# Pacing of the codebook gathers on the Pool queue, and a four-way split of the completion semaphore for one down-weight staging buffer

A Trainium2 kernel in raw Bass, reviewed for correctness before it was run.

## The reference

~~~python
import numpy as np
import jax
import jax.numpy as jnp
def _softmax(x, axis=-1):
    return jax.nn.softmax(x, axis=axis)
def _gelu(x):
    return jax.nn.gelu(x, approximate=True)
def _silu(x):
    return jax.nn.silu(x)
def _sigmoid(x):
    return jax.nn.sigmoid(x)
def _layernorm(x, axis=-1, eps=1e-05):
    m = jnp.mean(x, axis=axis, keepdims=True)
    v = jnp.var(x, axis=axis, keepdims=True)
    return (x - m) / jnp.sqrt(v + eps)
def _scatter_add(tgt, idx, src, axis=0):
    return tgt.at[idx].add(src)
def _segment_sum(src, seg, n):
    return jax.ops.segment_sum(src, seg, n)
kernel_name = 'mk_seq_postln_d1_jaxref_r8_d09523'
def setup_inputs(seed: int=0):
    np.random.seed(seed)
    _w = jnp.asarray
    def _L0_attn_setup():
        import jax, jax.numpy as jnp
        import numpy as np
        DEPTH, DIM, DFF, VOCAB = (4, 64, 256, 512)
        EPS = 1e-05
        def layernorm(x, w, b):
            mu = jnp.mean(x, axis=-1, keepdims=True)
            var = jnp.mean((x - mu) ** 2, axis=-1, keepdims=True)
            return (x - mu) * jax.lax.rsqrt(var + EPS) * w + b
        def sconv(x, phazor_c, last_conv_c):
            B, L, D = x.shape
            r = jnp.abs(phazor_c)
            p = jnp.tanh(r) * jnp.exp(1j * jnp.angle(phazor_c))
            prog = p[None, :] ** jnp.arange(L, dtype=jnp.float32)[:, None]
            filt_fft = jnp.fft.fft(prog, n=2 * L, axis=0)
            x_fft = jnp.fft.fft(x.astype(jnp.complex64), n=2 * L, axis=1)
            conv = jnp.fft.ifft(filt_fft[None] * x_fft, axis=1)[:, :L]
            conv = conv + last_conv_c[None, None, :] * prog[None] * p[None, None, :]
            return conv.real.astype(x.dtype)
        def _forward(x, Win, bin, ln1_w, ln1_b, phz_re, phz_im, lc_re, lc_im, sc_lin, ln2_w, ln2_b, W1, b1, W2, b2, lnl_w, lnl_b, Wout, bout):
            h = jnp.einsum('blv,dv->bld', x, Win) + bin
            def body(h, p):
                l1w, l1b, pr, pi, lr, li, scl, l2w, l2b, w1, b1_, w2, b2_ = p
                y = jax.nn.silu(layernorm(h, l1w, l1b))
                y = sconv(y, pr + 1j * pi, lr + 1j * li)
                h = h + y * scl
                y = layernorm(h, l2w, l2b)
                y = jax.nn.silu(jnp.einsum('bld,fd->blf', y, w1) + b1_)
                y = jnp.einsum('blf,df->bld', y, w2) + b2_
                return (h + y, None)
            xs = (ln1_w, ln1_b, phz_re, phz_im, lc_re, lc_im, sc_lin, ln2_w, ln2_b, W1, b1, W2, b2)
            h, _ = jax.lax.scan(body, h, xs)
            h = layernorm(h, lnl_w, lnl_b)
            return jnp.einsum('bld,vd->blv', h, Wout) + bout
        key = jax.random.key(seed)
        ks = jax.random.split(key, 20)
        f32 = jnp.float32
        inp = {}
        inp['x'] = jax.random.normal(ks[0], (2, 512, VOCAB), dtype=f32)
        inp['Win'] = jax.random.normal(ks[1], (DIM, VOCAB), dtype=f32) * VOCAB ** (-0.5)
        inp['bin'] = jnp.zeros((DIM,), f32)
        inp['ln1_w'] = jnp.ones((DEPTH, DIM), f32)
        inp['ln1_b'] = jnp.zeros((DEPTH, DIM), f32)
        ang = 2 * np.pi * jnp.arange(DIM, dtype=f32) / DIM
        mag = jnp.abs(jax.random.normal(ks[2], (DEPTH, DIM), dtype=f32))
        inp['phz_re'] = mag * jnp.cos(ang)[None]
        inp['phz_im'] = mag * jnp.sin(ang)[None]
        inp['lc_re'] = jax.random.normal(ks[3], (DEPTH, DIM), dtype=f32)
        inp['lc_im'] = jax.random.normal(ks[4], (DEPTH, DIM), dtype=f32)
        inp['sc_lin'] = jnp.ones((DEPTH, DIM), f32)
        inp['ln2_w'] = jnp.ones((DEPTH, DIM), f32)
        inp['ln2_b'] = jnp.zeros((DEPTH, DIM), f32)
        inp['W1'] = jax.random.normal(ks[5], (DEPTH, DFF, DIM), dtype=f32) * DIM ** (-0.5)
        inp['b1'] = jnp.zeros((DEPTH, DFF), f32)
        inp['W2'] = jax.random.normal(ks[6], (DEPTH, DIM, DFF), dtype=f32) * DFF ** (-0.5)
        inp['b2'] = jnp.zeros((DEPTH, DIM), f32)
        inp['lnl_w'] = jnp.ones((DIM,), f32)
        inp['lnl_b'] = jnp.zeros((DIM,), f32)
        inp['Wout'] = jax.random.normal(ks[7], (VOCAB, DIM), dtype=f32) * DIM ** (-0.5)
        inp['bout'] = jnp.zeros((VOCAB,), f32)
        return inp
    _L0_attn_in = _L0_attn_setup()
    def _L0_ffn_setup():
        import jax, jax.numpy as jnp
        import numpy as np
        H = 512
        I = 1376
        CS = 8
        CB = 8192
        def _dequant(codebook, idx):
            return codebook[idx].reshape(idx.shape[0], -1)
        key = jax.random.key(seed)
        k0, k1, k2, k3, k4 = jax.random.split(key, 5)
        x = jax.random.normal(k0, (4, 256, H), dtype=jnp.float32)
        codebook = jax.random.normal(k1, (CB, CS), dtype=jnp.float32)
        idx_gate = jax.random.randint(k2, (I, H // CS), 0, CB, dtype=jnp.int32)
        idx_up = jax.random.randint(k3, (I, H // CS), 0, CB, dtype=jnp.int32)
        idx_down = jax.random.randint(k4, (H, I // CS), 0, CB, dtype=jnp.int32)
        return {'x': x, 'codebook': codebook, 'idx_gate': idx_gate, 'idx_up': idx_up, 'idx_down': idx_down}
    _L0_ffn_in = _L0_ffn_setup()
    _d = {'L0_attn_x': _L0_attn_in['x'], 'L0_attn_Win': _L0_attn_in['Win'], 'L0_attn_bin': _L0_attn_in['bin'], 'L0_attn_ln1_w': _L0_attn_in['ln1_w'], 'L0_attn_ln1_b': _L0_attn_in['ln1_b'], 'L0_attn_phz_re': _L0_attn_in['phz_re'], 'L0_attn_phz_im': _L0_attn_in['phz_im'], 'L0_attn_lc_re': _L0_attn_in['lc_re'], 'L0_attn_lc_im': _L0_attn_in['lc_im'], 'L0_attn_sc_lin': _L0_attn_in['sc_lin'], 'L0_attn_ln2_w': _L0_attn_in['ln2_w'], 'L0_attn_ln2_b': _L0_attn_in['ln2_b'], 'L0_attn_W1': _L0_attn_in['W1'], 'L0_attn_b1': _L0_attn_in['b1'], 'L0_attn_W2': _L0_attn_in['W2'], 'L0_attn_b2': _L0_attn_in['b2'], 'L0_attn_lnl_w': _L0_attn_in['lnl_w'], 'L0_attn_lnl_b': _L0_attn_in['lnl_b'], 'L0_attn_Wout': _L0_attn_in['Wout'], 'L0_attn_bout': _L0_attn_in['bout'], 'L0_ffn_codebook': _L0_ffn_in['codebook'], 'L0_ffn_idx_gate': _L0_ffn_in['idx_gate'], 'L0_ffn_idx_up': _L0_ffn_in['idx_up'], 'L0_ffn_idx_down': _L0_ffn_in['idx_down']}
    _x0 = _d['L0_attn_x']
    _d['L0_attn_x'] = jax.random.normal(jax.random.fold_in(jax.random.key(seed), 1), (1, 2048, 512), dtype=_x0.dtype)
    del _x0
    return _d
def reference(L0_attn_x, L0_attn_Win, L0_attn_bin, L0_attn_ln1_w, L0_attn_ln1_b, L0_attn_phz_re, L0_attn_phz_im, L0_attn_lc_re, L0_attn_lc_im, L0_attn_sc_lin, L0_attn_ln2_w, L0_attn_ln2_b, L0_attn_W1, L0_attn_b1, L0_attn_W2, L0_attn_b2, L0_attn_lnl_w, L0_attn_lnl_b, L0_attn_Wout, L0_attn_bout, L0_ffn_codebook, L0_ffn_idx_gate, L0_ffn_idx_up, L0_ffn_idx_down):
    def _L0_attn_ref(x, Win, bin, ln1_w, ln1_b, phz_re, phz_im, lc_re, lc_im, sc_lin, ln2_w, ln2_b, W1, b1, W2, b2, lnl_w, lnl_b, Wout, bout):
        import jax, jax.numpy as jnp
        import numpy as np
        DEPTH, DIM, DFF, VOCAB = (4, 64, 256, 512)
        EPS = 1e-05
        def layernorm(x, w, b):
            mu = jnp.mean(x, axis=-1, keepdims=True)
            var = jnp.mean((x - mu) ** 2, axis=-1, keepdims=True)
            return (x - mu) * jax.lax.rsqrt(var + EPS) * w + b
        def sconv(x, phazor_c, last_conv_c):
            B, L, D = x.shape
            r = jnp.abs(phazor_c)
            p = jnp.tanh(r) * jnp.exp(1j * jnp.angle(phazor_c))
            prog = p[None, :] ** jnp.arange(L, dtype=jnp.float32)[:, None]
            filt_fft = jnp.fft.fft(prog, n=2 * L, axis=0)
            x_fft = jnp.fft.fft(x.astype(jnp.complex64), n=2 * L, axis=1)
            conv = jnp.fft.ifft(filt_fft[None] * x_fft, axis=1)[:, :L]
            conv = conv + last_conv_c[None, None, :] * prog[None] * p[None, None, :]
            return conv.real.astype(x.dtype)
        def _forward(x, Win, bin, ln1_w, ln1_b, phz_re, phz_im, lc_re, lc_im, sc_lin, ln2_w, ln2_b, W1, b1, W2, b2, lnl_w, lnl_b, Wout, bout):
            h = jnp.einsum('blv,dv->bld', x, Win) + bin
            def body(h, p):
                l1w, l1b, pr, pi, lr, li, scl, l2w, l2b, w1, b1_, w2, b2_ = p
                y = jax.nn.silu(layernorm(h, l1w, l1b))
                y = sconv(y, pr + 1j * pi, lr + 1j * li)
                h = h + y * scl
                y = layernorm(h, l2w, l2b)
                y = jax.nn.silu(jnp.einsum('bld,fd->blf', y, w1) + b1_)
                y = jnp.einsum('blf,df->bld', y, w2) + b2_
                return (h + y, None)
            xs = (ln1_w, ln1_b, phz_re, phz_im, lc_re, lc_im, sc_lin, ln2_w, ln2_b, W1, b1, W2, b2)
            h, _ = jax.lax.scan(body, h, xs)
            h = layernorm(h, lnl_w, lnl_b)
            return jnp.einsum('bld,vd->blv', h, Wout) + bout
        return _forward(x, Win, bin, ln1_w, ln1_b, phz_re, phz_im, lc_re, lc_im, sc_lin, ln2_w, ln2_b, W1, b1, W2, b2, lnl_w, lnl_b, Wout, bout)
    def _L0_ffn_ref(x, codebook, idx_gate, idx_up, idx_down):
        import jax, jax.numpy as jnp
        import numpy as np
        H = 512
        I = 1376
        CS = 8
        CB = 8192
        def _dequant(codebook, idx):
            return codebook[idx].reshape(idx.shape[0], -1)
        Wg = _dequant(codebook, idx_gate)
        Wu = _dequant(codebook, idx_up)
        Wd = _dequant(codebook, idx_down)
        g = jnp.einsum('bsh,ih->bsi', x, Wg)
        u = jnp.einsum('bsh,ih->bsi', x, Wu)
        h = jax.nn.silu(g) * u
        return jnp.einsum('bsi,hi->bsh', h, Wd)
    x = L0_attn_x
    x = _layernorm(x + _L0_attn_ref(x, L0_attn_Win, L0_attn_bin, L0_attn_ln1_w, L0_attn_ln1_b, L0_attn_phz_re, L0_attn_phz_im, L0_attn_lc_re, L0_attn_lc_im, L0_attn_sc_lin, L0_attn_ln2_w, L0_attn_ln2_b, L0_attn_W1, L0_attn_b1, L0_attn_W2, L0_attn_b2, L0_attn_lnl_w, L0_attn_lnl_b, L0_attn_Wout, L0_attn_bout), axis=-1)
    x = _layernorm(x + _L0_ffn_ref(x, L0_ffn_codebook, L0_ffn_idx_gate, L0_ffn_idx_up, L0_ffn_idx_down), axis=-1)
    return x
_drawn_inputs = setup_inputs
def setup_inputs(seed=0):
    import zlib
    import numpy as np
    out = dict(_drawn_inputs(seed))
    spreads = {'L0_attn_bin': (0.0, 0.1),
     'L0_attn_ln1_w': (1.0, 0.2),
     'L0_attn_ln1_b': (0.0, 0.1),
     'L0_attn_sc_lin': (1.0, 0.2),
     'L0_attn_ln2_w': (1.0, 0.2),
     'L0_attn_ln2_b': (0.0, 0.1),
     'L0_attn_b1': (0.0, 0.1),
     'L0_attn_b2': (0.0, 0.1),
     'L0_attn_lnl_w': (1.0, 0.2),
     'L0_attn_lnl_b': (0.0, 0.1),
     'L0_attn_bout': (0.0, 0.1)}
    factors = {'L0_attn_lc_re': 6.355, 'L0_attn_lc_im': 4.905}
    for name, (base, spread) in spreads.items():
        noise = np.random.default_rng([zlib.crc32(name.encode()), seed]).standard_normal(out[name].shape)
        drawn = base * np.exp(spread * noise) if base else spread * noise
        out[name] = jnp.asarray(drawn.astype(out[name].dtype))
    for name, factor in factors.items():
        out[name] = (out[name] * factor).astype(out[name].dtype)
    return out
~~~

## The kernel before

This version passed the check below.

Parts that the change does not touch are left out, as marked.

~~~python
from contextlib import ExitStack
import numpy as np
import concourse.bass as bass
from concourse import mybir
F32 = mybir.dt.float32
F32R = mybir.dt.float32r
I32 = mybir.dt.int32
U16 = mybir.dt.uint16
ALU = mybir.AluOpType
ACT = mybir.ActivationFunctionType
P = 128
EPS = 1e-5
TINY = 1e-30
LN1_W, LN1_B, SC_LIN, LN2_W, LN2_B, B2, PHZ_RE, PHZ_IM, LC_RE, LC_IM, B1 = range(11)
PER_LAYER = 12
COS_C, SIN_C, DECAY, STATE0, B1P = 12, 13, 14, 15, 16
LAYER_COLS = 18
def build(nc, a, out):
    L, D = a["L0_attn_ln1_w"].shape
    T, V = a["L0_attn_x"].shape[1:]
    FF = a["L0_attn_W1"].shape[1]
    CB, CS = a["L0_ffn_codebook"].shape
    INNER = a["L0_ffn_idx_gate"].shape[0]
    C = 512
    NC = T // C
    NT = T // P
    TPC = C // P
    KT = V // P
    FK = FF // P
    FULL = INNER // P
    REST = INNER - FULL * P
    JG = V // CS
    JD = P // CS
    JH = JG // 2
    JP = JG + JH
    GROUPS = JP // JD
    QUADS = JP // 4
    TILES = FULL + 1
    PICKED = TILES - 1
    LOW = 512
    LT = LOW // P
    HIGH = CB // LOW
    SHARES = (6, 4)
    TURN_DOWN = (8, 6)
    FIRST_DOWN = 8
    EXTRA = 16
    JE = JP - EXTRA
    AHEAD = 4
    NL = L * PER_LAYER
    LNL_W, LNL_B, BIN, ROWS = NL, NL + 1, NL + 2, NL + 3
    x_in = a["L0_attn_x"][0].rearrange("(t p) v -> p t v", p=P)
    y_out = out[0].rearrange("(t p) v -> p t v", p=P)
    ctx = ExitStack()
    attn_ctx = ExitStack()
    parts = nc.dram_tensor("index_parts", (PICKED + 1, 2, JP, P), U16).ap()
    with ctx:
        def sb(name, shape, dt=F32, where=ctx):
            return where.enter_context(nc.sbuf_tensor(name, shape, dt))
        def sem(name):
            return ctx.enter_context(nc.semaphore(name))
        bank = [ctx.enter_context(nc.psum_tensor(f"bank{i}", [P, 512], F32)) for i in range(8)]
        x = sb("x", [P, NT, V])
        x1t_hi = sb("x1t_hi", [P, KT, T], F32R)
        ident = sb("ident", [P, P])
        stage_gate = [sb(f"stage_gate{b}", [P, V // 2]) for b in range(2)]
        stage_down = [sb(f"stage_down{b}", [P, KT, P]) for b in range(2)]
        idx_gate = [sb(f"idx_gate{b}", [P, JH], I32) for b in range(2)]
        idx_down = [sb(f"idx_down{b}", [P, KT, JD], I32) for b in range(2)]
        stage_more = sb("stage_more", [P, JE * CS])
        idx_more = sb("idx_more", [P, JE], I32)
        stats = sb("stats", [P, NT, 6])
        mv = sb("mv", [P, NT, 2])
        rstd = sb("rstd", [P, NT])
        shift = sb("shift", [P, NT])
        warm = sb("warm", [P, 1])
        eps = sb("eps", [P, 1])
        book = [sb(f"book{p}", [P, LT, CS * HIGH], F32R) for p in range(2)]
        adder = sb("adder", [P, 2 * P - CS], F32R)
        low_of = sb("low_of", [P, LT])
        high_of = sb("high_of", [P, 1])
        with attn_ctx:
            def at(name, shape, dt=F32):
                return sb(name, shape, dt, attn_ctx)
            sq = at("sq", [P, NC, C])
            rs = at("rs", [P, NC, C])
            xn = at("xn", [P, NC, C])
            g = at("g", [P, NC, C])
            h = at("h", [D, T])
            ff = at("ff", [P, NC, FK, C])
            hn = at("hn", [D + 1, T])
            woutt = at("woutt", [D + 1, V])
            book_in = at("book_in", [P, HIGH, LT, CS])
            adder_in = at("adder_in", [P, 2 * P - CS])
            iota_low = at("iota_low", [P, LT], I32)
            iota_m = at("iota_m", [P, 1], I32)
            parts_t = at("parts_t", [JP, PICKED + 1, 2, P], U16)
            rows = at("rows", [ROWS, P])
            cols = at("cols", [P, L, LAYER_COLS])
            last_cols = at("last_cols", [P, 3])
            lay = at("lay", [P, LAYER_COLS])
            tab = at("tab", [P, L, C])
            tab_l = at("tab_l", [P, C])
            cosp = at("cosp", [P, L, 10])
            sinp = at("sinp", [P, L, 10])
            small = at("small", [P, 12, L])
            sgn = at("sgn", [P, 1])
            perm = at("perm", [P, P])
            dup_ident = at("dup_ident", [P, D])
            centre = at("centre", [D, P])
            mean_p = at("mean_p", [P, P])
            mean_d = at("mean_d", [D, P])
            turn = at("turn", [P, P])
            turn_a = at("turn_a", [P, P])
            scale_add = at("scale_add", [P, D])
            w1_in = at("w1_in", [P, L * FK, D])
            w2_in = at("w2_in", [D, L, FF])
            win_in = at("win_in", [D, V])
            wout_in = at("wout_in", [P, KT, D])
            w1t_all = at("w1t_all", [D, L, FF])
            w2t_all = at("w2t_all", [P, L, FK, D])
            w1t = at("w1t", [D, FF])
            w2t = at("w2t", [P, FK, D])
            wint = at("wint", [P, KT, D])
            bout_row = at("bout_row", [1, V])
        xt, tabq, tmp = ff, g, xn
        high_f, low_f = (b[:, :, :].rearrange("p c n -> p (c n)")[:, 0:(PICKED + 1) * JP] for b in (sq, rs))
        high_i, low_i = (b[:, :, :].bitcast(I32).rearrange("p c n -> p (c n)")[:, 0:(PICKED + 1) * JP] for b in (sq, rs))
        picked_idx = high_i.rearrange("p (k j) -> p k j", k=PICKED + 1)
        x1t_lo = sb("x1t_lo", [P, KT, T], F32R)
        wg = [sb(f"wg{b}", [P, 2, KT, P], F32R) for b in range(2)]
        wu = [sb(f"wu{b}", [P, 2, KT, P], F32R) for b in range(2)]
        wd = [sb(f"wd{b}", [P, 2, V], F32R) for b in range(2)]
        prod = sb("prod", [P, 2, C])
        act_hi = sb("act_hi", [P, 2, T], F32R)
        act_lo = sb("act_lo", [P, 2, T], F32R)
        one_hot = [sb(f"one_hot{b}", [P, LT, 4 * P], F32R) for b in range(2)]
        chosen = [sb(f"chosen{b}", [P, 2, 4 * P], F32R) for b in range(2)]
        bc = [sb(f"bc{b}", [P, 2, 4 * P], U16) for b in range(4)]
        sem_names = """gate_index_in0 gate_index_in1 down_index_in0 down_index_in1 gate_in0 gate_in1 down_in0 down_in1
            x_in0 x_in1 x_in2 x_in3 rows_in w_in bout_in consts_made masks_made turned_w turned_x x_kept h_made bout_made
            cols_made phase_sqrt phase_tanh q_made mag_made link b1_sum b1_made layer_cols w_copied
            centred squared averaged rooted normed silu_made rotated scanned damped mixed h_mid normed2
            spread ff_made ff_back last_normed attn_out x_added aggregated rstd_made shift_made warmed x1_made x1_turned x1_hi x1_lo
            turned_stage w_hi w_lo gate_made up_made gate_silu product act_hi_made act_lo_made
            down_made down_added out_normed stored h_sum book_in idx_in idx_cleared idx_split parts_turned
            parts_kept parts_out bc_in0 bc_in1 bc_in2 bc_in3 one_hot_made candidates chosen_made more_in idx_more_in more_turned more_hi more_lo summed picked_kept iotas_made book_made w_kept eps_made means_made bout_sum
            stage_claimed spread_claimed rows_claimed lay_kept turn_begun turned_back stats_made""".split()
        s = {n: sem(n) for n in sem_names}
        ROW_DMAS = 10 + FK + 3
        def quads_before(n, slot):
            return slot if n is None else n * QUADS + slot + EXTRA // 4
        block = ctx.enter_context(nc.Block())
        @block.sync
        def _(sp):
            ig, iu = a["L0_ffn_idx_gate"], a["L0_ffn_idx_up"]
            idn = a["L0_ffn_idx_down"].rearrange("(q p) j -> p q j", p=P)
            last = FULL * P
            def gate_index(b, k, waited):
                if waited is not None:
                    sp.wait_ge(s[f"gate_in{b}"], waited * (16 * JH))
                    sp.sem_inc(s["rows_claimed"], 1)
                sp.dma_start(idx_gate[b][:, :], ig[bass.ds(k * P, P), JH:JG]).then_inc(s[f"gate_index_in{b}"], 16)
            def down_index(b, k, waited):
                if waited is not None:
                    sp.wait_ge(s[f"down_in{b}"], waited * (16 * KT * JD))
                    sp.sem_inc(s["rows_claimed"], 1)
                sp.dma_start(idx_down[b][:, :, :], idn[:, :, bass.ds(k * JD, JD)]).then_inc(s[f"down_index_in{b}"], 16)
            def spread_parts(n, slots):
                for slot in slots:
                    sp.wait_ge(s["chosen_made"], quads_before(n, slot) - 3)
                    sp.sem_inc(s["spread_claimed"], 1)
                    src = parts[bass.ds(n, 1), :, 4 * slot:4 * slot + 4, :].rearrange("o m j p -> o m (j p)").to_broadcast([P, 2, 4 * P])
                    sp.dma_start(bc[slot % 4][:, :, :], src).then_inc(s[f"bc_in{slot % 4}"], 16)
            sp.dma_start(idx_more[:, 0:JG], iu[0:P, :]).then_inc(s["idx_more_in"], 16)
            sp.dma_start(idx_more[:, JG:JE], ig[0:P, 0:JH - EXTRA]).then_inc(s["idx_more_in"], 16)
            per_layer = ["L0_attn_ln1_w", "L0_attn_ln1_b", "L0_attn_sc_lin", "L0_attn_ln2_w", "L0_attn_ln2_b", "L0_attn_b2",
                         "L0_attn_phz_re", "L0_attn_phz_im", "L0_attn_lc_re", "L0_attn_lc_im"]
            for n, name in enumerate(per_layer):
                sp.dma_start(rows[n:NL:PER_LAYER, :].rearrange("l (o d) -> l o d", o=2),
                             a[name].rearrange("l (o d) -> l o d", o=1).to_broadcast([L, 2, D])).then_inc(s["rows_in"], 16)
            for k in range(FK):
                sp.dma_start(rows[B1 + k:NL:PER_LAYER, :], a["L0_attn_b1"][:, k * P:(k + 1) * P]).then_inc(s["rows_in"], 16)
            for n, name in ((LNL_W, "L0_attn_lnl_w"), (LNL_B, "L0_attn_lnl_b"), (BIN, "L0_attn_bin")):
                sp.dma_start(rows[n:n + 1, :].rearrange("r (o d) -> r o d", o=2),
                             a[name].rearrange("(r o d) -> r o d", r=1, o=1).to_broadcast([1, 2, D])).then_inc(s["rows_in"], 16)
            sp.dma_start(picked_idx[:, 0:PICKED - 1, 0:JG], iu[P:last, :].rearrange("(k p) j -> p k j", p=P)).then_inc(s["idx_in"], 16)
            sp.dma_start(picked_idx[:, 0:PICKED - 1, JG:JP], ig[P:last, 0:JH].rearrange("(k p) j -> p k j", p=P)).then_inc(s["idx_in"], 16)
            for b in range(2):
                gate_index(b, b, None)
                down_index(b, b, None)
            sp.wait_ge(s["idx_cleared"], 2)
            sp.dma_start(picked_idx[:, PICKED, 0:EXTRA], ig[0:P, JH - EXTRA:JH]).then_inc(s["idx_in"], 16)
            sp.dma_start(picked_idx[0:REST, PICKED - 1, 0:JG], iu[last:INNER, :]).then_inc(s["idx_in"], 16)
            sp.dma_start(picked_idx[0:REST, PICKED - 1, JG:JP], ig[last:INNER, 0:JH]).then_inc(s["idx_in"], 16)
            for half in range(2):
                sp.dma_start(book_in[:, 8 * half:8 * half + 8, :, :],
                             a["L0_ffn_codebook"][half * CB // 2:(half + 1) * CB // 2, :].rearrange("(h k p) e -> p h k e", k=LT, p=P)
                             ).then_inc(s["book_in"], 16)
            for k in range(PICKED + 1):
                sp.wait_ge(s["parts_kept"], k + 1)
                sp.dma_start(parts[k].rearrange("m j p -> j m p"), parts_t[:, k, :, :]).then_inc(s["parts_out"], 16)
            sp.wait_ge(s["parts_out"], 16 * (PICKED + 1))
            sp.wait_ge(s["last_normed"], NC)
            for slot in range(EXTRA // 4):
                src = parts[PICKED:PICKED + 1, :, 4 * slot:4 * slot + 4, :].rearrange("o m j p -> o m (j p)").to_broadcast([P, 2, 4 * P])
                sp.dma_start(bc[slot % 4][:, :, :], src).then_inc(s[f"bc_in{slot % 4}"], 16)
            with sp.Fori(0, FULL // 2 - 1) as i:
                for b in range(2):
                    turned = TURN_DOWN[b] + 5
                    spread_parts(2 * i + b, range(4))
                    gate_index(b, 2 * i + 2 + b, i + 1)
                    spread_parts(2 * i + b, range(4, turned))
                    down_index(b, 2 * i + 2 + b, i + 1)
                    spread_parts(2 * i + b, range(turned, QUADS))
            spread_parts(PICKED - 2, range(4))
            sp.wait_ge(s["gate_in0"], (FULL // 2) * (16 * JH))
            sp.dma_start(idx_gate[0][0:REST, :], ig[last:INNER, JH:JG]).then_inc(s["gate_index_in0"], 16)
            spread_parts(PICKED - 2, range(4, TURN_DOWN[0] + 5))
            sp.wait_ge(s["down_in0"], (FULL // 2) * (16 * KT * JD))
            sp.dma_start(idx_down[0][:, :, 0:REST // CS], idn[:, :, FULL * JD:]).then_inc(s["down_index_in0"], 16)
            spread_parts(PICKED - 2, range(TURN_DOWN[0] + 5, QUADS))
            spread_parts(PICKED - 1, range(QUADS))
            for t in range(NT):
                sp.wait_ge(s["out_normed"], t + 1)
                sp.dma_start(y_out[:, t, :], x[:, t, :]).then_inc(s["stored"], 16)
            sp.wait_ge(s["stored"], 16 * NT)
        @block.gpsimd
        def _(pool):
            pool.memset(ident[:, :], 0.0).then_inc(s["consts_made"], 1)
            pool.memset(perm[:, :], 0.0).then_inc(s["consts_made"], 1)
            pool.memset(dup_ident[:, :], 0.0).then_inc(s["consts_made"], 1)
            pool.wait_ge(s["consts_made"], 3)
            pool.affine_select(out=ident[:, :], in_=ident[:, :], compare_op=ALU.not_equal, fill=1.0, base=0,
                               pattern=[[-1, P]], channel_multiplier=1).then_inc(s["masks_made"], 1)
            for base, m in ((-D, perm), (D, perm), (0, dup_ident), (-D, dup_ident)):
                if base == D or (base == -D and m is dup_ident):
                    pool.wait_ge(s["masks_made"], 2 if m is perm else 4)
                pool.affine_select(out=m[:, :], in_=m[:, :], compare_op=ALU.not_equal, fill=1.0, base=base,
                                   pattern=[[-1, m.shape[1]]], channel_multiplier=1).then_inc(s["masks_made"], 1)
            pool.memset(adder_in[:, :], 0.0).then_inc(s["consts_made"], 1)
            pool.wait_ge(s["consts_made"], 4)
            block8 = adder_in[:, P - CS:P]
            pool.memset(block8, 1.0).then_inc(s["consts_made"], 1)
            pool.iota(iota_low[:, :], pattern=[[P, LT]], base=0, channel_multiplier=1).then_inc(s["iotas_made"], 1)
            pool.iota(iota_m[:, :], pattern=[[0, 1]], base=0, channel_multiplier=1).then_inc(s["iotas_made"], 1)
            pool.wait_ge(s["consts_made"], 5)
            pool.affine_select(out=block8, in_=block8, compare_op=ALU.is_ge, fill=0.0, base=0,
                               pattern=[[-HIGH, CS]], channel_multiplier=1).then_inc(s["masks_made"], 1)
            pool.wait_ge(s["masks_made"], 6)
            pool.affine_select(out=block8, in_=block8, compare_op=ALU.is_ge, fill=0.0, base=HIGH - 1,
                               pattern=[[HIGH, CS]], channel_multiplier=-1).then_inc(s["masks_made"], 1)
            def gather(dst, idx, sm):
                pool.indirect_dma_start(dst, None, a["L0_ffn_codebook"],
                                        bass.IndirectOffsetOnAxis(ap=idx, axis=0)).then_inc(sm, 16)
            def gather_gate(b, n):
                for j in range(JH):
                    gather(stage_gate[b][0:n, j * CS:(j + 1) * CS], idx_gate[b][0:n, j:j + 1], s[f"gate_in{b}"])
            def gather_down(b, jd):
                for q in range(KT):
                    for j in range(jd):
                        gather(stage_down[b][:, q, j * CS:(j + 1) * CS], idx_down[b][:, q, j:j + 1], s[f"down_in{b}"])
            def may_gather(index_in, arrived, turned):
                pool.wait_ge(s[index_in], arrived)
                pool.wait_ge(s["turned_stage"], turned)
                pool.sem_inc(s["stage_claimed"], 1)
            pool.wait_ge(s["idx_more_in"], 32)
            for j in range(JE):
                gather(stage_more[:, j * CS:(j + 1) * CS], idx_more[:, j:j + 1], s["more_in"])
            with pool.Fori(0, FULL // 2) as i:
                for b in range(2):
                    k = 2 * i + b
                    k = 2 * i + b
                    may_gather(f"gate_index_in{b}", i * 16 + 16, 2 * k - 3 + AHEAD)
                    gather_gate(b, P)
                    may_gather(f"down_index_in{b}", i * 16 + 16, 2 * k - 2 + AHEAD)
                    gather_down(b, JD)
            may_gather("gate_index_in0", (FULL // 2) * 16 + 16, 2 * FULL - 3 + AHEAD)
            gather_gate(0, REST)
            may_gather("down_index_in0", (FULL // 2) * 16 + 16, 2 * FULL - 2 + AHEAD)
            gather_down(0, REST // CS)
        @block.scalar
        def _(act):
            def load_x(c):
                act.dma_start(x[:, c * TPC:(c + 1) * TPC, :], x_in[:, c * TPC:(c + 1) * TPC, :]).then_inc(s[f"x_in{c}"], 16)
            load_x(0)
            act.dma_start(win_in[:, :], a["L0_attn_Win"]).then_inc(s["w_in"], 16)
            act.dma_start(w1_in[:, :, :], a["L0_attn_W1"].rearrange("l (k p) d -> p (l k) d", p=P)).then_inc(s["w_in"], 16)
            act.dma_start(w2_in[:, :, :], a["L0_attn_W2"].rearrange("l d f -> d l f")).then_inc(s["w_in"], 16)
            act.dma_start(wout_in[:, :, :], a["L0_attn_Wout"].rearrange("(k p) d -> p k d", p=P)).then_inc(s["w_in"], 16)
            act.dma_start(bout_row[:, :], a["L0_attn_bout"].rearrange("(o v) -> o v", o=1)).then_inc(s["bout_in"], 16)
            for c in range(1, NC):
                load_x(c)
            def keep_x(t):
                act.wait_ge(s["turned_x"], t + 1)
                c = t // TPC
                if c >= 2:
                    act.wait_ge(s["h_sum"], c - 1)
                act.activation(xt[:, c % 2 * 2:c % 2 * 2 + 2, :, (t % TPC) * P:(t % TPC + 1) * P],
                               bank[4 + t % 4][:, :].rearrange("p (a b n) -> p a b n", a=2, b=2), ACT.Copy).then_inc(s["x_kept"], 1)
            def keep_h(c):
                act.wait_ge(s["h_sum"], c + 1)
                act.activation(h[:, c * C:(c + 1) * C], bank[c][0:D, :], ACT.Identity, bias=last_cols[0:D, 2:3]).then_inc(s["h_made"], 1)
            for t in range(TPC):
                keep_x(t)
            act.wait_ge(s["q_made"], 1)
            act.activation(small[:, 8, :], small[:, 7, :], ACT.Sqrt).then_inc(s["phase_sqrt"], 1)
            for t in range(TPC, 2 * TPC):
                keep_x(t)
            act.wait_ge(s["mag_made"], 1)
            act.activation(cols[:, :, DECAY], small[:, 9, :], ACT.Tanh).then_inc(s["phase_tanh"], 1)
            act.wait_ge(s["cols_made"], 1)
            keep_h(0)
# ... lines 313 to 321 left out
            def root(dst, src):
                return act.activation(dst, src, ACT.Abs_reciprocal_sqrt, bias=eps[0:dst.shape[0], :])
            act.sem_inc(s["warmed"], AHEAD)
            act.wait_ge(s["eps_made"], 1)
            with act.Fori(0, L) as l:
# ... lines 327 to 376 left out
            def keep_picked(b, n, g):
                act.wait_ge(s["summed"], quads_before(n, 4 * g + 4))
                w, q = (wu[b], g) if g < KT else (wg[b], g - KT)
                act.activation(w[:, :, q, :], bank[3][:, 0:2 * P].rearrange("p (m n) -> p m n", m=2), ACT.Copy).then_inc(s["picked_kept"], 1)
            def gate_hi(b, k, n):
# ... lines 382 to 391 left out
            def product_hi(b, k, n, c):
                act.wait_ge(s["product"], NC * k + c + 1 + AHEAD)
                act.activation(act_hi[0:n, b, c * C:(c + 1) * C], prod[0:n, c % 2, :], ACT.Copy).then_inc(s["act_hi_made"], 1)
            act.sem_inc(s["picked_kept"], AHEAD - 1)
            act.sem_inc(s["gate_silu"], AHEAD)
            act.wait_ge(s["more_turned"], 1)
            act.activation(wu[0][:, 0, :, :], bank[1][:, :].rearrange("p (k n) -> p k n", k=KT), ACT.Copy).then_inc(s["more_hi"], 1)
# ... lines 399 to 401 left out
            act.activation(wg[0][:, :, 1, :], bank[3][:, 0:2 * P].rearrange("p (m n) -> p m n", m=2), ACT.Copy).then_inc(s["picked_kept"], 1)
            with act.Fori(0, FULL // 2) as i:
                for b in range(2):
                    k = 2 * i + b
# ... lines 406 to 419 left out
            def out_roots(c):
                act.wait_ge(s["aggregated"], NT + (c + 1) * TPC)
                tiles = slice(c * TPC, (c + 1) * TPC)
                root(rstd[:, tiles], mv[:, tiles, 1:2].rearrange("p t o -> p (t o)")).then_inc(s["rstd_made"], 1)
            gate_hi(0, FULL, REST)
            for c in range(NC):
                silu(0, FULL, REST, c)
                product_hi(0, FULL, REST, c)
                if c == 0:
                    down_hi(0, FULL, REST)
                if c == NC - 2:
                    out_roots(0)
# ... lines 432 to 437 left out
        def _(pe):
            def mm(dst, lhs, rhs, start=True, stop=True):
                return pe.matmul(dst, lhs, rhs, start=start, stop=stop)
            pe.sem_inc(s["turned_stage"], AHEAD)
            pe.wait_ge(s["masks_made"], 1)
            pe.wait_ge(s["rows_in"], 16 * ROW_DMAS)
# ... lines 444 to 494 left out
            for k in range(PICKED + 1):
                if k < 4:
                    pe.wait_ge(s["x_kept"], NT)
                else:
                    pe.wait_ge(s["parts_kept"], k - 3)
                for m, part in enumerate((low_f, high_f)):
                    last = pe.transpose(bank[4 + k % 4][0:JP, m * P:(m + 1) * P], part[:, k * JP:(k + 1) * JP], ident[:, :])
                last.then_inc(s["parts_turned"], 1)
            pe.wait_ge(s["parts_kept"], PICKED + 1)
# ... lines 504 to 537 left out
                pe.wait_ge(s["h_made"], L * NC + c + 1)
                mm(bank[c][:, :], centre[:, :], h[:, c * C:(c + 1) * C]).then_inc(s["centred"], 1)
            for c in range(NC):
                pe.wait_ge(s["squared"], L * 2 * NC + c + 1)
                mm(bank[4 + c][:, :], mean_d[:, :], sq[0:D, c, :]).then_inc(s["averaged"], 1)
            def turn_x1(t):
                pe.wait_ge(s["x1_made"], t + 1)
                if t >= 4:
                    pe.wait_ge(s["x1_lo"], t - 3)
                for k in range(KT):
                    last = pe.transpose(bank[4 + t % 4][:, k * P:(k + 1) * P], x[:, t, k * P:(k + 1) * P], ident[:, :])
                last.then_inc(s["x1_turned"], 1)
            pe.wait_ge(s["last_normed"], NC)
            for t in range(NT + 3):
                if t < NT:
                    if t >= 4:
                        pe.wait_ge(s["x_added"], t - 3)
                    mm(bank[t % 4][:, :], hn[:, t * P:(t + 1) * P], woutt[:, :]).then_inc(s["attn_out"], 1)
                if t >= 3:
                    turn_x1(t - 3)
            def exact3(dst, w, v, start, stop):
                mm(dst, w[0], v[0], start, False)
                mm(dst, w[0], v[1], False, False)
                return mm(dst, w[1], v[0], False, stop)
            def candidates(n, slot):
                done = quads_before(n, slot)
                pe.wait_ge(s["one_hot_made"], done + 1)
                if n is not None or slot >= 2:
                    pe.wait_ge(s["chosen_made"], done - 1)
                for m in range(2):
                    for q in range(LT):
                        last = mm(bank[4 + 2 * (slot % 2) + m][:, :], book[m][:, q, :], one_hot[slot % 2][:, q, :], q == 0, q == LT - 1)
                last.then_inc(s["candidates"], 1)
            def add_up(n, slot):
                pe.wait_ge(s["chosen_made"], quads_before(n, slot) + 1)
                if n is not None and slot % 4 == 0:
                    pe.wait_ge(s["picked_kept"], n * GROUPS + slot // 4 + AHEAD)
                for jj in range(4):
                    j = slot % 4 * 4 + jj
                    last = mm(bank[3][:, 0:2 * P].rearrange("p (m n) -> p m n", m=2), adder[:, P - CS - CS * j:2 * P - CS - CS * j],
                              chosen[slot % 2][:, :, jj * P:(jj + 1) * P], j == 0, j == JD - 1)
                last.then_inc(s["summed"], 1)
            def turn_gate(b, i, k, n):
                pe.wait_ge(s["gate_silu"], NC * k + AHEAD)
                pe.wait_ge(s[f"gate_in{b}"], i * (16 * JH) + 16 * JH)
                for q in range(2):
                    last = pe.transpose(bank[0][:, q * P:q * P + n], stage_gate[b][0:n, q * P:(q + 1) * P], ident[0:n, 0:n])
                last.then_inc(s["turned_stage"], 1)
            def turn_down(b, i, n):
                if b == 0:
                    pe.wait_ge(s["down_added"], NT * i + AHEAD)
                pe.wait_ge(s[f"down_in{b}"], i * (16 * KT * JD) + 16 * KT * (n // CS))
                for q in range(KT):
                    last = pe.transpose(bank[2][0:n, q * P:(q + 1) * P], stage_down[b][:, q, 0:n], ident[:, :])
                last.then_inc(s["turned_stage"], 1)
            def hidden(b, k, n, c, share, shares):
                tok = slice(c * C, (c + 1) * C)
                count = 2 * KT * 3
                for m in range(share * count // shares, (share + 1) * count // shares):
                    is_up, (q, part) = m // (KT * 3), divmod(m % (KT * 3), 3)
                    first, last = m % (KT * 3) == 0, m % (KT * 3) == KT * 3 - 1
                    w, dst, made, read = (wu[b], 1, "up_made", "product") if is_up else (wg[b], 0, "gate_made", "gate_silu")
                    if m == 0 and c == 0:
                        pe.wait_ge(s["picked_kept"], k * GROUPS + AHEAD)
                        pe.wait_ge(s["w_hi"], 2 * k + 1)
                        pe.wait_ge(s["w_lo"], 2 * k + 1)
                    if first:
                        pe.wait_ge(s[read], NC * k + c + AHEAD)
                    done = mm(bank[dst][0:n, :], w[:, part // 2, q, 0:n], (x1t_hi, x1t_lo, x1t_hi)[part][:, q, tok], first, last)
                    if last:
                        done.then_inc(s[made], 1)
            def down(i, k, n, tiles, t, banks):
                if t == 0:
                    pe.wait_ge(s["w_hi"], 2 * k + 2)
                    pe.wait_ge(s["w_lo"], 2 * k + 2)
                if t % TPC == 0:
                    pe.wait_ge(s["act_hi_made"], NC * k + t // TPC + 1)
                    pe.wait_ge(s["act_lo_made"], NC * k + t // TPC + 1 + AHEAD)
                if t >= len(banks):
                    pe.wait_ge(s["down_added"], NT * i + t + 1 - len(banks) + AHEAD)
                tok = slice(t * P, (t + 1) * P)
                for b in range(tiles):
                    last = exact3(bank[banks[t % len(banks)]][:, :], (act_hi[0:n, b, tok], act_lo[0:n, b, tok]),
                                  (wd[b][0:n, 0, :], wd[b][0:n, 1, :]), b == 0, b == tiles - 1)
                last.then_inc(s["down_made"], 1)
            pe.wait_ge(s["x_added"], NT)
            pe.wait_ge(s["more_in"], 16 * JE)
            for dst, first, count in ((1, 0, KT), (2, KT, 1)):
                for q in range(count):
                    last = pe.transpose(bank[dst][:, q * P:(q + 1) * P], stage_more[:, (first + q) * P:(first + q + 1) * P], ident[:, :])
                last.then_inc(s["more_turned"], 1)
            for slot in range(EXTRA // 4 + 1):
                if slot < 2:
                    pe.wait_ge(s["x1_lo"], NT - 2 + 2 * slot)
                if slot < EXTRA // 4:
                    candidates(None, slot)
                if slot:
                    add_up(None, slot - 1)
            pe.wait_ge(s["more_hi"], 2)
            pe.wait_ge(s["more_lo"], 2)
            with pe.Fori(0, FULL // 2) as i:
                for b in range(2):
                    k = 2 * i + b
                    for slot in range(QUADS + 1):
# ... lines 642 to 654 left out
                        if slot == QUADS:
                            add_up(k, slot - 1)
            turn_gate(0, FULL // 2, FULL, REST)
            for c in range(NC + 1):
                if c < NC:
                    hidden(0, FULL, REST, c, 0, 1)
                if c == 0:
                    turn_down(0, FULL // 2, REST)
                else:
                    for t in range((c - 1) * TPC, c * TPC):
                        down(FULL // 2, FULL, REST, 1, t, (2, 4, 5, 6))
        @block.vector
        def _(v):
# ... lines 668 to 672 left out
            def tt(o, x0, x1, op):
                return v.tensor_tensor(o, x0, x1, op)
            v.sem_inc(s["act_lo_made"], AHEAD)
            v.sem_inc(s["product"], AHEAD)
            v.sem_inc(s["down_added"], AHEAD)
            v.memset(picked_idx[REST:P, PICKED - 1, :], 0).then_inc(s["idx_cleared"], 1)
            v.memset(picked_idx[:, PICKED, EXTRA:JP], 0).then_inc(s["idx_cleared"], 1)
# ... lines 680 to 697 left out
            S = [small[:, n, :] for n in range(12)]
# ... lines 699 to 774 left out
            with v.Fori(0, L) as l:
# ... lines 776 to 787 left out
                for c in range(NC):
# ... lines 789 to 791 left out
                    if c:
                        v.wait_ge(s["rotated"], l * (NC - 1) + c)
                    state = bank[4 + c - 1][:, 0:1] if c else lay[:, STATE0:STATE0 + 1]
                    v.tensor_tensor_scan(g[:, c, :], lay[:, DECAY:DECAY + 1].to_broadcast([P, C]), xn[:, c, :], state,
                                         ALU.mult, ALU.add).then_inc(s["scanned"], 1)
# ... lines 797 to 817 left out
            for q in range(LT):
                link(v.tensor_copy(book[0][:, q, :].rearrange("p (e h) -> p h e", e=CS), book_in[:, :, q, :]))
                tt(book[1][:, q, :].rearrange("p (e h) -> p h e", e=CS), book_in[:, :, q, :],
                   book[0][:, q, :].rearrange("p (e h) -> p h e", e=CS).bitcast(F32), ALU.subtract).then_inc(s["book_made"], 1)
            for c in range(NC):
                v.wait_ge(s["rooted"], L * 2 * NC + c + 1)
# ... lines 824 to 838 left out
            def one_hots(n, slot):
                v.wait_ge(s[f"bc_in{slot % 4}"], 16 if n is None else n * (16 * QUADS // 4) + 16 * (slot // 4) + 32)
                if n is not None or slot >= 2:
                    v.wait_ge(s["candidates"], quads_before(n, slot) - 1)
# ... lines 843 to 896 left out
            choose(None, 3)
            with v.Fori(0, FULL // 2) as i:
                for b in range(2):
                    k = 2 * i + b
# ... lines 901 to 923 left out
                    if b:
                        for t in range(QUADS - 1 - FIRST_DOWN, NT):
                            add_down(i, t, (2,))
            gate_lo(0, FULL, REST)
            for c in range(NC + 1):
                if c < NC:
                    product(0, FULL, REST, c)
                    product_lo(0, FULL, REST, c)
                if c == 0:
                    down_lo(0, FULL, REST)
                else:
                    for t in range((c - 1) * TPC, c * TPC):
                        add_down(FULL // 2, t, (2, 4, 5, 6))
                        v.wait_ge(s["down_added"], NT * (FULL // 2) + t + 1 + AHEAD)
                        measure(t, NT + t)
                if c >= 2:
                    make_shift((c - 2) * TPC, TPC, NT + c - 1)
            make_shift((NC - 1) * TPC, TPC, NT + NC)
_INS = ["L0_attn_x", "L0_attn_Win", "L0_attn_bin", "L0_attn_ln1_w", "L0_attn_ln1_b", "L0_attn_phz_re", "L0_attn_phz_im",
# ... lines 943 to 945 left out
def kernel(**inputs):
# ... lines 947 to 950 left out
    for name in _INS:
        array = np.ascontiguousarray(inputs[name])
        arrays[f"in_{name}"] = array
        args[name] = nc.dram_tensor(f"in_{name}", array.shape, mybir.dt.from_np(array.dtype), kind="ExternalInput").ap()
    shape = inputs["L0_attn_x"].shape
    out = nc.dram_tensor("out_x", shape, F32, kind="ExternalOutput").ap()
# ... lines 957 to 960 left out
~~~

## The change

The change spaces out the indirect gathers that fill `stage_gate` by putting short memsets of a scratch tile, `idle`, between them on the Pool engine. The two buffers get different pacing: a small memset after every gather for buffer 0, and a pair of full-width ones after every fourth gather for buffer 1. Completion of the gathers into `stage_down[0]` is spread over four semaphores, `down_part0` to `down_part3`, chosen by `j % 4`. The SP and PE waits are rewritten so that each waits for all four shares.

~~~diff
--- before.py
+++ after.py
@@ -72,8 +72,9 @@
         mv = sb("mv", [P, NT, 2])
         rstd = sb("rstd", [P, NT])
         shift = sb("shift", [P, NT])
         warm = sb("warm", [P, 1])
+        idle = sb("idle", [P, 512])
         eps = sb("eps", [P, 1])
         book = [sb(f"book{p}", [P, LT, CS * HIGH], F32R) for p in range(2)]
         adder = sb("adder", [P, 2 * P - CS], F32R)
         low_of = sb("low_of", [P, LT])
@@ -135,9 +136,9 @@
         act_lo = sb("act_lo", [P, 2, T], F32R)
         one_hot = [sb(f"one_hot{b}", [P, LT, 4 * P], F32R) for b in range(2)]
         chosen = [sb(f"chosen{b}", [P, 2, 4 * P], F32R) for b in range(2)]
         bc = [sb(f"bc{b}", [P, 2, 4 * P], U16) for b in range(4)]
-        sem_names = """gate_index_in0 gate_index_in1 down_index_in0 down_index_in1 gate_in0 gate_in1 down_in0 down_in1
+        sem_names = """gate_index_in0 gate_index_in1 down_index_in0 down_index_in1 gate_in0 gate_in1 down_part0 down_part1 down_part2 down_part3 down_in1
             x_in0 x_in1 x_in2 x_in3 rows_in w_in bout_in consts_made masks_made turned_w turned_x x_kept h_made bout_made
             cols_made phase_sqrt phase_tanh q_made mag_made link b1_sum b1_made layer_cols w_copied
             centred squared averaged rooted normed silu_made rotated scanned damped mixed h_mid normed2
             spread ff_made ff_back last_normed attn_out x_added aggregated rstd_made shift_made warmed x1_made x1_turned x1_hi x1_lo
@@ -161,10 +162,15 @@
                     sp.sem_inc(s["rows_claimed"], 1)
                 sp.dma_start(idx_gate[b][:, :], ig[bass.ds(k * P, P), JH:JG]).then_inc(s[f"gate_index_in{b}"], 16)
             def down_index(b, k, waited):
                 if waited is not None:
-                    sp.wait_ge(s[f"down_in{b}"], waited * (16 * KT * JD))
-                    sp.sem_inc(s["rows_claimed"], 1)
+                    if b:
+                        sp.wait_ge(s["down_in1"], waited * (16 * KT * JD))
+                        sp.sem_inc(s["rows_claimed"], 1)
+                    else:
+                        for part in range(4):
+                            sp.wait_ge(s[f"down_part{part}"], waited * (16 * KT * JD // 4))
+                            sp.sem_inc(s["rows_claimed"], 1)
                 sp.dma_start(idx_down[b][:, :, :], idn[:, :, bass.ds(k * JD, JD)]).then_inc(s[f"down_index_in{b}"], 16)
             def spread_parts(n, slots):
                 for slot in slots:
                     sp.wait_ge(s["chosen_made"], quads_before(n, slot) - 3)
@@ -215,9 +221,10 @@
             spread_parts(PICKED - 2, range(4))
             sp.wait_ge(s["gate_in0"], (FULL // 2) * (16 * JH))
             sp.dma_start(idx_gate[0][0:REST, :], ig[last:INNER, JH:JG]).then_inc(s["gate_index_in0"], 16)
             spread_parts(PICKED - 2, range(4, TURN_DOWN[0] + 5))
-            sp.wait_ge(s["down_in0"], (FULL // 2) * (16 * KT * JD))
+            for part in range(4):
+                sp.wait_ge(s[f"down_part{part}"], (FULL // 2) * (16 * KT * JD // 4))
             sp.dma_start(idx_down[0][:, :, 0:REST // CS], idn[:, :, FULL * JD:]).then_inc(s["down_index_in0"], 16)
             spread_parts(PICKED - 2, range(TURN_DOWN[0] + 5, QUADS))
             spread_parts(PICKED - 1, range(QUADS))
             for t in range(NT):
@@ -254,12 +261,18 @@
                                         bass.IndirectOffsetOnAxis(ap=idx, axis=0)).then_inc(sm, 16)
             def gather_gate(b, n):
                 for j in range(JH):
                     gather(stage_gate[b][0:n, j * CS:(j + 1) * CS], idx_gate[b][0:n, j:j + 1], s[f"gate_in{b}"])
+                    if b == 0:
+                        pool.memset(idle[:, 0:8], 0.0)
+                    elif j % 4 == 3:
+                        pool.memset(idle[:, :], 0.0)
+                        pool.memset(idle[:, :], 0.0)
             def gather_down(b, jd):
                 for q in range(KT):
                     for j in range(jd):
-                        gather(stage_down[b][:, q, j * CS:(j + 1) * CS], idx_down[b][:, q, j:j + 1], s[f"down_in{b}"])
+                        gather(stage_down[b][:, q, j * CS:(j + 1) * CS], idx_down[b][:, q, j:j + 1],
+                               s["down_in1"] if b else s[f"down_part{j % 4}"])
             def may_gather(index_in, arrived, turned):
                 pool.wait_ge(s[index_in], arrived)
                 pool.wait_ge(s["turned_stage"], turned)
                 pool.sem_inc(s["stage_claimed"], 1)
@@ -585,9 +598,13 @@
                 last.then_inc(s["turned_stage"], 1)
             def turn_down(b, i, n):
                 if b == 0:
                     pe.wait_ge(s["down_added"], NT * i + AHEAD)
-                pe.wait_ge(s[f"down_in{b}"], i * (16 * KT * JD) + 16 * KT * (n // CS))
+                if b:
+                    pe.wait_ge(s["down_in1"], i * (16 * KT * JD) + 16 * KT * (n // CS))
+                else:
+                    for part in range(4):
+                        pe.wait_ge(s[f"down_part{part}"], i * (16 * KT * JD // 4) + 16 * KT * (n // CS // 4))
                 for q in range(KT):
                     last = pe.transpose(bank[2][0:n, q * P:(q + 1) * P], stage_down[b][:, q, 0:n], ident[:, :])
                 last.then_inc(s["turned_stage"], 1)
             def hidden(b, k, n, c, share, shares):
~~~

## The check

The check is the build for the chip, then a run in the instruction-level simulator with its race detector on. The run must end, and the outputs must be finite and agree with the reference within bounds. The ways it can end:

A. it passes
B. a data race: two accesses to the same memory (SBUF, PSUM or DRAM) that nothing orders, a PSUM bank conflict among them
C. a semaphore race: a wait that different increments can meet, or an increment or clear that is not ordered with a wait and can change what the wait sees
D. deadlock or hang: instructions wait on each other for ever, whether the build finds the cycle, the simulator stops, or the run times out
E. NaN or inf turns up in an output or on the way
F. wrong values: finite, but they differ from the reference by more than the check allows
G. a read of memory that was never written or still holds another tile's data, or an access out of bounds
H. the build refuses the kernel: no space, an operand or instruction that the hardware rules do not allow, or a check of the builder such as low-precision accumulation
I. the chip stops the program with an error

## The review, before the run

**Semaphore split, counts.** `gather_down(0, 16)` issues 4×16 = 64 gathers, so each part receives 16 gathers, or 256.
- PE waits for `i * (16 * KT * JD // 4) + 16 * KT * (n // CS // 4)`, which is 256i + 256 at n = 128.
- SP waits for `waited * 256` with `waited = i + 1`, which is the same total.
- The tail is `gather_down(0, 12)`. Each part gets 3×4 = 12 gathers, or 192. PE waits for 5·256 + 16·4·3 = 1472 = 1280 + 192, which is exact.
- SP's tail wait is 5·256 = 1280, also exact.

Every wait asks for the full total of all gathers issued so far on its part. A partial completion of several DMAs cannot satisfy it.

**Early increments of the next trip.** Gathers for the next trip need `down_index_in0`. SP raises it only after waiting on all four parts. They also need `turned_stage`, which PE raises after its own four waits and its transposes. `idx_down[0]` and `stage_down[0]` therefore keep their old protection.

**Names.** `down_in0` is gone from `sem_names`. Every visible user was rewritten: `down_index`, the SP tail, `gather_down` and `turn_down`. About 109 semaphores are in use, of the 256 on the core, of which some are reserved.

**Deadlock.** The memsets wait for nothing and only lengthen Pool's stream. No new cycle arises.

**SBUF space.** `idle` costs 2 KiB per partition. The persistent tiles come to about 83.7 KB and the late group (`x1t_lo` to `bc`) to 126,976 bytes, so about 210.7 KB in all. The Trainium skill's "SBUF — State Buffer" page gives about 208 KiB (212,992 bytes) usable. It fits with roughly 2 KB to spare.

The attention group and the late group both shift by the same 2048 bytes. Their overlay, and the ordering that protects it, is unchanged.

**Bounds, dtype, numerics.** `idle` is fp32 `[P, 512]`. The slices `[:, 0:8]` and `[:, :]` are legal and nothing reads them. No arithmetic on the output path changes, so NaN or wrong values have no source here.

**Least trusted place: the writes to `idle`.** For buffer 0, `pool.memset(idle[:, 0:8], 0.0)` runs 32 times per gate gather. For buffer 1, two adjacent `pool.memset(idle[:, :], 0.0)` run 8 times. Over five loop trips and the tail that is 5·(32 + 16) + 32 = 272 writes to overlapping bytes.

None of them has a `.then_inc`, and no wait on Pool concerns the completion of an earlier one. The waits in `may_gather` name index DMAs and PE transposes, neither of which depends on a memset. Only issue order separates these writes.

The rest of the kernel does not rely on issue order for same-engine hazards outside PE:
- Pool's pure write-after-write on `adder_in` is guarded: `pool.memset(adder_in...)`, then `pool.wait_ge(s["consts_made"], 4)`, then `pool.memset(block8, 1.0)`.
- The two-step masks wait on `masks_made`.
- The scratch tile `warm` has a semaphore, `warmed`, pre-incremented by `AHEAD` on ACT. That looks like an ordering of successive throwaway writes, though its uses are in omitted lines.

The Trainium skill's "GPSIMD Engine Reference" says consecutive Pool instructions are not a barrier: completion gates only whoever waits on the instruction's semaphore. On silicon each core rewrites its own partitions with the same zero, so the data would be harmless. A detector that orders accesses by completion and semaphore edges still sees two unordered writes to the same SBUF bytes. The first pair is `idle[:, 0:8]` at j = 0 and j = 1 of the first trip.

The remaining doubt is whether the detector accepts in-order write-after-write on one engine. If it does, nothing else here fails. A repair would give each memset an increment and have the next one wait for it, or use disjoint slices with an ordered reuse.

Chances: A 37%, B 55%, C 3%, D 1%, E 0.5%, F 0.5%, G 0.5%, H 2%, I 0.5%.

Forecast: B

## The result

The version failed with a data race.

~~~text
RaceCondition: Single-core race (core 0)
WRITE(idle) without proper synchronization with prior op WRITE(idle) which is Pool instruction #101, but this WRITE is only synchronized with Pool instructions through #18.
Prior Instruction I-1088 :  PL Memset out=[dt.float32@idle_set:[[512, 128], [1, 8]]] mode=Const constant=0 
Current Instruction I-1092 :  PL Memset out=[dt.float32@idle_set:[[512, 128], [1, 8]]] mode=Const constant=0 
~~~

## The repair

A later version passed the same check. Against the failing version:

~~~diff
--- before.py
+++ after.py
@@ -67,19 +67,18 @@
         idx_gate = [sb(f"idx_gate{b}", [P, JH], I32) for b in range(2)]
         idx_down = [sb(f"idx_down{b}", [P, KT, JD], I32) for b in range(2)]
         stage_more = sb("stage_more", [P, JE * CS])
         idx_more = sb("idx_more", [P, JE], I32)
         stats = sb("stats", [P, NT, 6])
         mv = sb("mv", [P, NT, 2])
         rstd = sb("rstd", [P, NT])
         shift = sb("shift", [P, NT])
         warm = sb("warm", [P, 1])
-        idle = sb("idle", [P, 512])
         eps = sb("eps", [P, 1])
         book = [sb(f"book{p}", [P, LT, CS * HIGH], F32R) for p in range(2)]
         adder = sb("adder", [P, 2 * P - CS], F32R)
         low_of = sb("low_of", [P, LT])
         high_of = sb("high_of", [P, 1])
         with attn_ctx:
             def at(name, shape, dt=F32):
                 return sb(name, shape, dt, attn_ctx)
             sq = at("sq", [P, NC, C])
@@ -139,19 +138,19 @@
         bc = [sb(f"bc{b}", [P, 2, 4 * P], U16) for b in range(4)]
         sem_names = """gate_index_in0 gate_index_in1 down_index_in0 down_index_in1 gate_in0 gate_in1 down_part0 down_part1 down_part2 down_part3 down_in1
             x_in0 x_in1 x_in2 x_in3 rows_in w_in bout_in consts_made masks_made turned_w turned_x x_kept h_made bout_made
             cols_made phase_sqrt phase_tanh q_made mag_made link b1_sum b1_made layer_cols w_copied
             centred squared averaged rooted normed silu_made rotated scanned damped mixed h_mid normed2
             spread ff_made ff_back last_normed attn_out x_added aggregated rstd_made shift_made warmed x1_made x1_turned x1_hi x1_lo
             turned_stage w_hi w_lo gate_made up_made gate_silu product act_hi_made act_lo_made
             down_made down_added out_normed stored h_sum book_in idx_in idx_cleared idx_split parts_turned
             parts_kept parts_out bc_in0 bc_in1 bc_in2 bc_in3 one_hot_made candidates chosen_made more_in idx_more_in more_turned more_hi more_lo summed picked_kept iotas_made book_made w_kept eps_made means_made bout_sum
-            stage_claimed spread_claimed rows_claimed lay_kept turn_begun turned_back stats_made""".split()
+            stage_claimed spread_claimed rows_claimed lay_kept row_begun turn_begun turned_back stats_made""".split()
         s = {n: sem(n) for n in sem_names}
         ROW_DMAS = 10 + FK + 3
         def quads_before(n, slot):
             return slot if n is None else n * QUADS + slot + EXTRA // 4
         block = ctx.enter_context(nc.Block())
         @block.sync
         def _(sp):
             ig, iu = a["L0_ffn_idx_gate"], a["L0_ffn_idx_up"]
             idn = a["L0_ffn_idx_down"].rearrange("(q p) j -> p q j", p=P)
@@ -257,22 +256,19 @@
             pool.affine_select(out=block8, in_=block8, compare_op=ALU.is_ge, fill=0.0, base=HIGH - 1,
                                pattern=[[HIGH, CS]], channel_multiplier=-1).then_inc(s["masks_made"], 1)
             def gather(dst, idx, sm):
                 pool.indirect_dma_start(dst, None, a["L0_ffn_codebook"],
                                         bass.IndirectOffsetOnAxis(ap=idx, axis=0)).then_inc(sm, 16)
             def gather_gate(b, n):
                 for j in range(JH):
                     gather(stage_gate[b][0:n, j * CS:(j + 1) * CS], idx_gate[b][0:n, j:j + 1], s[f"gate_in{b}"])
                     if b == 0:
-                        pool.memset(idle[:, 0:8], 0.0)
-                    elif j % 4 == 3:
-                        pool.memset(idle[:, :], 0.0)
-                        pool.memset(idle[:, :], 0.0)
+                        pool.sem_inc(s["row_begun"], 1)
             def gather_down(b, jd):
                 for q in range(KT):
                     for j in range(jd):
                         gather(stage_down[b][:, q, j * CS:(j + 1) * CS], idx_down[b][:, q, j:j + 1],
                                s["down_in1"] if b else s[f"down_part{j % 4}"])
             def may_gather(index_in, arrived, turned):
                 pool.wait_ge(s[index_in], arrived)
                 pool.wait_ge(s["turned_stage"], turned)
                 pool.sem_inc(s["stage_claimed"], 1)
~~~

## Which parts matter

Each of these was run through the same check:

- only the part of the repair at lines 148 to 148 (from `stage_claimed spread_claimed rows_claimed lay_kept turn_begun turned_b`) of the failing version: failed with a data race, as before
- the repair without its part at lines 76 to 76 (from `idle = sb("idle", [P, 512])`) of the failing version: passed the check

## Why

**The fault.** `gather_gate` writes one scratch tile, `idle`, again and again from the Pool engine. For buffer 0 the line is `pool.memset(idle[:, 0:8], 0.0)` after every gather. For buffer 1 it is two adjacent `pool.memset(idle[:, :], 0.0)` after every fourth. None of these carries a `.then_inc`, and no wait depends on one of them, so each write to those bytes follows the previous one by issue order alone. The race detector does not accept issue order on Pool as an ordering between two such memsets.

**The message, counted out.** Both instructions it prints are 8-column memsets, so both come from the `b == 0` branch. Count Pool's compute instructions and DMAs, leaving out waits and `sem_inc`.
- Three memsets come first, then five `affine_select`s: `ident`, two on `perm`, two on `dup_ident`. That is 8.
- The memset of `adder_in` is 9, the memset of `block8` is 10, and the two iotas are 11 and 12.
- The two `affine_select`s on `block8` are 13 and 14.
- JE = 96 − 16 = 80, so the gathers into `stage_more` are 15 to 94.
- The first gate gather is 95 and the first memset of `idle` is 96.

The last wait on Pool that a Pool compute instruction satisfies is `pool.wait_ge(s["masks_made"], 6)`. Its sixth increment is the first `affine_select` on `block8`, number 13 here. From 13 to 96 is 83, and from #18 to #101 is also 83. The tool's numbers run five higher, and nothing printed explains that offset. On this count #101 is the memset at j = 0 of the first trip, and the current instruction is the next write of the same bytes, at j = 1.

Between the two stands only one gather. The later waits in `may_gather` concern index DMAs and PE transposes. They say nothing of a finished memset.

**The repair.** The part that removes the fault is in `gather_gate`. All three memset lines go, and buffer 0 gets `pool.sem_inc(s["row_begun"], 1)` instead. A semaphore increment writes no SBUF, so there is no pair of writes left to order. The race is removed, not hidden, because the accesses themselves are gone. No printed line waits on `row_begun`.

- Adding `row_begun` to `sem_names` only declares the name. That part alone failed with the same data race. The new `sem_inc` needs it in order to find `s["row_begun"]`.
- Deleting `idle = sb("idle", [P, 512])` has nothing to do with the fault. The repair without that part passed, with the tile allocated and never written.

The four-way split into `down_part0` to `down_part3` is unchanged in the passing version, so it was not at fault.

**Not settled.** The wide buffer-1 memsets have the same defect by reading. The check stopped at an earlier pair, so no run shows them reported. Keeping the memsets and giving each an increment that the next one waits for should also order them (not run). The repair drops the pacing of buffer 1 and replaces that of buffer 0 with something shorter or longer. Nothing shows how the timing compares.

## On a chip

Probably only the checker objects: every memset writes the same zero and nothing in the printed code reads `idle`. The Trainium skill's "GPSIMD Engine Reference" says each Pool core serves its own 16 partitions of every instruction, and its warning concerns a read of partitions that another core wrote, which does not occur here. No chip run is shown.

## The review in hindsight

The review named the tile, the engine, the missing increment and the first pair, "`idle[:, 0:8]` at j = 0 and j = 1 of the first trip". The count of Pool instructions bears this out.

The deciding step was the comparison with older code on the same engine. The memset of `adder_in` is followed by `pool.wait_ge(s["consts_made"], 4)` before the overlapping memset of `block8`. That is a plain write-after-write on Pool, guarded by a semaphore in a version that passed. It suggested that in-order issue was not enough, though a guard in a passing version does not show that the guard was needed; the run settled it.

The appeal to `warm` and `warmed` was weaker, since their uses are not printed, and the review said so.

The checks of `down_part0` to `down_part3` also held: those lines are kept in the version that passed.

## What to carry to other kernels

When a change adds filler work for timing, treat its scratch tile as a real buffer. Under this check, repeated writes of the same bytes from Pool need an ordering by completion, such as an increment on the earlier write that the later one waits for, even when the value is constant and nobody reads it. Look for how the kernel already orders two overlapping writes on the same engine. A filler instruction that touches no memory leaves no such pair of writes, though whether it gives the wanted delay has to be measured.
